# A change to a kernel

A Trainium2 kernel in raw Bass. Each change is traced through the code before it is run; then its result is given, and at the end why.

## The inputs

From the reference program:

~~~python
kernel_name = 'mk_macaron_d1_jaxref_r8_7ffc76'
~~~

The reference program's inputs, by name, type and shape:

~~~text
L0_attn_up_x: float32 [4, 1024, 128]
L0_attn_W_up: float32 [128, 256]
L0_attn_b_up: float32 [256]
L0_attn_conv_w: float32 [128, 3]
L0_attn_conv_b: float32 [128]
L0_attn_W_delta: float32 [128, 128]
L0_attn_b_delta: float32 [128]
L0_attn_W_B: float32 [128, 64]
L0_attn_b_B: float32 [64]
L0_attn_W_C: float32 [128, 64]
L0_attn_b_C: float32 [64]
L0_attn_A_log: float32 [128, 64]
L0_attn_D_skip: float32 [128]
L0_attn_W_down: float32 [128, 128]
L0_attn_b_down: float32 [128]
L0_ffn_gate_w: float32 [64, 128]
L0_ffn_gate_bias: float32 [64]
L0_ffn_Wg: float32 [64, 88, 128]
L0_ffn_Wu: float32 [64, 88, 128]
L0_ffn_Wd: float32 [64, 128, 88]
L0_ffn_Sg: float32 [176, 128]
L0_ffn_Su: float32 [176, 128]
L0_ffn_Sd: float32 [128, 176]
~~~

## The kernel

This version passes the check below. Parts that the changes do not touch are left out, as marked.

~~~python
from contextlib import ExitStack
import concourse.bass as bass
from concourse import mybir
F32 = mybir.dt.float32
F16 = mybir.dt.float16
ALU = mybir.AluOpType
ACT = mybir.ActivationFunctionType
AX_X = mybir.AxisListType.X
ds = bass.ds
P = 128
BATCH, SEQ = 4, 1024
TOKENS = BATCH * SEQ
BLK = 512
NBLK = TOKENS // BLK
HALVES = SEQ // BLK
SUB = BLK // P
HSLOTS = 4
HLAG = 3
PREP = 20
MAGIC = 0x5F3759DF
NEWTON = 3
STATE = 64
CH = P // 2
PAIRS = STATE // 2
SCANS = 2 * PAIRS
SLOTS = 4
YLAG = 3
TAPS = 3
EXPERTS, INNER, SHARED = 64, 88, 176
# ... lines 30 to 42 left out
V_UPL, V_UPR, V_TAP, V_CONV, V_DELTA, V_B, V_C, V_SKIP, V_DOWN = 0, 1, 2, 5, 6, 7, 8, 9, 10
NVEC = 11
def macaron(nc, x_in, w_up, w_delta, w_b2, w_c2, w_down, vecs_in, a_log, gate_wt, gate_bias,
            wg_in, wu_in, wd_in, wd_last, row_of_expert_in, states_in, fold_in, eye_in, eye16_in, out):
    ctx = ExitStack()
    with ctx:
# ... lines 49 to 58 left out
        F2 = sb("F2", [P, BATCH * (SEQ + TAPS - 1)])
        F3 = sb("F3", [P, TOKENS])
        F4 = sb("F4", [P, TOKENS])
        xh = F1[:, :].bitcast(F16)
        rwt = F2[:, :].bitcast(F16)
# ... lines 64 to 66 left out
        gate = F4
        bs = sb("b_halves", [P, TOKENS], F16)
# ... lines 69 to 76 left out
        decay = [arena[:, k * SEQ:(k + 1) * SEQ] for k in range(2)]
        c_row = [arena[:, (2 + k) * SEQ:(3 + k) * SEQ] for k in range(2)]
        state = [arena[:, (4 + k) * SEQ:(5 + k) * SEQ] for k in range(SLOTS)]
        w_up_sb, w_delta_sb, w_b_sb, w_c_sb = [state[-1][:, lo * P:hi * P] for lo, hi in ((0, 2), (2, 3), (3, 4), (4, 5))]
        w_down_sb = sb("w_down_sb", [P, P])
        vecs = sb("vecs", [P, NVEC])
        a_neg = sb("a_neg", [P, STATE])
        gate_w_sb = sb("gate_w_sb", [P, EXPERTS])
        gate_b_sb = sb("gate_b_sb", [P, EXPERTS])
# ... lines 86 to 92 stand in the diff
        cf, bf = cs[:, :].bitcast(F32), bs[:, :].bitcast(F32)
        cent, sq, xn = [cf[:, k * BLK:(k + 1) * BLK] for k in range(3)]
        sqs = [cf[:, k * BLK:(k + 1) * BLK] for k in range(2)]
# ... lines 96 to 109 stand in the diff
        s_states = sem("states_loaded")
        s_again = sem("tables_loaded_again")
        s_stage = [sem(f"stage_loaded{k}") for k in range(4)]
        s_split = sem("weights_split")
        s_const = sem("constants_set")
        s_aneg = sem("a_neg_ready")
        s_out = sem("out_stored")
        s_mean, s_cent, s_sq, s_var, s_rstd, s_rstd_ps, s_xn = map(sem, (
# ... lines 118 to 121 left out
        s_xhi, s_xlo = sem("x_high"), sem("x_low")
        s_logit, s_expo, s_rwp, s_rwt_ps, s_rwt = map(sem, (
            "logits_ready", "exp_ready", "routing_ready", "routing_transposed", "routing_stored"))
        s_vec = sem("vector_chain")
        s_g, s_u, s_rw, s_silu, s_prod, s_hid, s_hhi, s_hlo, s_dn, s_xadd = map(sem, (
# ... lines 127 to 133 left out
        s_taps = sem("conv_chain")
        s_pad = sem("left_padded")
        s_rep, s_back = [sem(f"replicated{k}") for k in range(2)], [sem(f"x_back{k}") for k in range(2)]
        s_bps, s_cps, s_dec, s_crow, s_dbx, s_scan, s_term, s_yacc, s_skip, s_gated = map(sem, (
            "b_spread", "c_spread", "decay_ready", "c_copied", "dbx_ready", "scan_done", "term_ready",
            "term_added", "y_skip", "gated_ready"))
        s_mix, s_xmix = sem("mixer_rows"), sem("x_mixed")
        s_pass = sem("passed")
        s_whi = sem("weight_highs_made")
        CREDIT = {s_cent: 1, s_silu: 2, s_prod: 2, s_hid: 2, s_hlo: 2, s_dn: HSLOTS, s_xadd: 1, s_xlo: 1,
                  s_lsb: 2, s_gate: 2, s_rel: 2, s_bl: 4, s_dl: 1, s_scan: 2, s_crow: 1, s_term: 4,
                  s_yacc: SLOTS, s_skip: 1, s_xmix: 2, s_x1: 1, s_vec: 1, m_cent: 2, m_var: 2, m_norm: 2}
        def done(s, i):
            return CREDIT[s] + i + 1
        chunks = []
        for w, src, n in ((wg, wg_in, ROWS // 3), (wu, wu_in, ROWS // 3), (wd, wd_in, (TILES - 1) * P // 3)):
            for c in range(3):
                chunks.append((w, c * n, n, src[:, c * n:(c + 1) * n], P))
        chunks.append((wd, (TILES - 1) * P, P, wd_last, LAST))
        stage_of = [(F3, 0), (F3, 2048), (F4, 0), (F4, 2048)]
        def stage(c):
# ... lines 155 to 161 stand in the diff
        def _(sp):
            for k in range(4):
                w = TOKENS // 4
                sp.dma_start(x[:, k * w:(k + 1) * w], x_in[:, k * w:(k + 1) * w]).then_inc(s_x, 16)
            for dst, src in ((gate_w_sb[:, :], gate_wt), (gate_b_sb[:, :], gate_bias), (eye16, eye16_in),
                             (eye[:, :], eye_in), (row_of_expert, row_of_expert_in), (vecs[:, :], vecs_in),
                             (a_neg[:, :], a_log), (fold[:, :], fold_in), (w_down_sb[:, :], w_down),
                             (w_up_sb, w_up), (w_delta_sb, w_delta), (w_b_sb, w_b2), (w_c_sb, w_c2)):
                sp.dma_start(dst, src).then_inc(s_small, 16)
            for c, (w, at, n, src, rows) in enumerate(chunks):
                if c >= 4:
                    sp.wait_ge(s_split, c - 4 + 1)
                sp.dma_start(stage(c), src).then_inc(s_stage[c % 4], 16)
            sp.dma_start(states_sb[:, :], states_in).then_inc(s_states, 16)
            def store(layer):
                with sp.Fori(0, NBLK) as blk:
                    sp.wait_ge(s_xadd, done(s_xadd, layer * NBLK + blk))
                    sp.dma_start(out[:, ds(blk * BLK, BLK)], x[:, ds(blk * BLK, BLK)]).then_inc(s_out, 16)
            store(0)
            sp.wait_ge(s_out, 16 * NBLK)
            up, lo, hi = slice(CH, P), slice(0, CH), slice(CH, P)
            for b in range(BATCH):
                at = slice(b * SEQ, (b + 1) * SEQ)
                sp.wait_ge(s_dxs, HALVES * (b + 1))
                if b >= 2:
                    sp.wait_ge(s_scan, done(s_scan, (b - 1) * SCANS - 1))
                for src, dst in zip((delta, dx), upper[b % 2]):
                    sp.dma_start(dst[lo, :], src[up, at]).then_inc(s_rep[b % 2], 16)
                    sp.dma_start(dst[hi, :], src[up, at]).then_inc(s_rep[b % 2], 16)
                sp.wait_ge(s_rep[b % 2], REP * (b // 2) + 16 * 4)
# ... lines 192 to 204 stand in the diff
        NCONST = 8
        @block.tensor
        def _(pe):
            for s in (s_dn, s_yacc, m_var):
                pe.sem_inc(s, CREDIT[s])
            def mm(dst, lhsT, rhs, start=True, stop=True):
                return pe.matmul(dst, lhsT, rhs, start=start, stop=stop)
            def column_of_rstd(t):
# ... lines 213 to 237 stand in the diff
            def weight_rows(blk, n):
                pe.wait_ge(s_rwt, n + 1)
                if not (isinstance(n, int) and n == 0):
                    pe.wait_ge(s_hid, done(s_hid, n * TILES - (TILES - ROUTED_TILES) - 1))
                mm(bank[:, 4, :], row_of_expert, rwt[:, ds(blk * BLK, BLK)]).then_inc(s_rw, 1)
            def rows(blk, j, u, k):
# ... lines 244 to 249 left out
                pe.wait_ge(s_silu, u + 1)
                product(bank[:, k, :], wg).then_inc(s_g, 1)
                pe.wait_ge(s_prod, u + 1)
                product(bank[:, 2 + k, :], wu).then_inc(s_u, 1)
            def down(j, u, slot, start=False, stop=False):
                pe.wait_ge(s_hlo, done(s_hlo, u))
                wh, wl = wd[0][:, ds(j * P, P)], wd[1][:, ds(j * P, P)]
                mm(bank[:, 6, :], wh, hid_hi[slot], start, False)
# ... lines 258 to 267 stand in the diff
                def tiles(blk, last=False):
                    u = base + blk * TILES
                    def step(q, j, k, start=False):
                        rows(blk, q + j, u + q + j, j % 2)
# ... lines 272 to 277 stand in the diff
                        step(0, HSLOTS + place, place)
                        if not last:
                            prepare(place, blk + 1, layer * NBLK + blk + 1)
                    with pe.Fori(1 + PREP // HSLOTS, ROUTED_TILES // HSLOTS) as q:
                        for k in range(HSLOTS):
                            step(HSLOTS * q, k, k)
# ... lines 284 to 287 left out
                    for k in range(HLAG):
                        if not last:
                            if k == 0:
                                weight_rows(blk + 1, layer * NBLK + blk + 1)
                                pe.wait_ge(s_xlo, done(s_xlo, layer * NBLK + blk + 1))
                            rows(blk + 1, k, u + TILES + k, k % 2)
                        j = TILES - HLAG + k
                        down(j, u + j, j % HSLOTS if j < ROUTED_TILES else HSLOTS + j - ROUTED_TILES,
                             stop=(k == HLAG - 1))
                weight_rows(0, layer * NBLK)
# ... lines 298 to 306 stand in the diff
                    for t in range(SUB):
                        i = mm(bank[:, 2, ds(n * SUB + t, 1)], sqs[k][:, t * P:(t + 1) * P], mean_w[:, :])
                    i.then_inc(m_var, 1)
                for k in range(2):
                    mm(bank[:, k, :], mean_w[:, :].broadcast_to([P, P]), x[:, k * BLK:(k + 1) * BLK]).then_inc(m_mean, 1)
                with pe.Fori(0, NBLK // 2 - 1) as n:
                    for k in range(2):
                        variance(2 * n + k, k)
                        pe.wait_ge(m_cent, 2 * n + k + 3)
                        mm(bank[:, k, :], mean_w[:, :].broadcast_to([P, P]), x[:, ds((2 * n + k + 2) * BLK, BLK)]).then_inc(m_mean, 1)
# ... lines 317 to 324 left out
                pe.wait_ge(m_norm, done(m_norm, NBLK - 1))
                with pe.Fori(0, BATCH) as b:
                    for h in range(HALVES):
                        n = b * HALVES + h
                        src = normed[:, ds(b * SEQ + h * BLK, BLK)]
                        pe.wait_ge(s_lsb, n + 1)
                        mm(bank[:, h, :], w_up_sb[:, 0:P], src).then_inc(s_l, 1)
                        pe.wait_ge(s_gate, n + 1)
                        mm(bank[:, 2 + h, :], w_up_sb[:, P:2 * P], src).then_inc(s_r, 1)
                pe.wait_ge(s_lsb, done(s_lsb, NBLK - 1))
                pe.wait_ge(s_gate, done(s_gate, NBLK - 1))
                with pe.Fori(0, BATCH) as b:
                    for h in range(HALVES):
                        n = b * HALVES + h
                        src = conv_x[:, ds(b * SEQ + h * BLK, BLK)]
                        pe.wait_ge(s_x1, done(s_x1, b))
                        pe.wait_ge(s_rel, n + 1)
                        mm(bank[:, h, :], w_delta_sb, src).then_inc(s_zd, 1)
                        pe.wait_ge(s_bl, 2 * n + 1)
                        mm(bank[:, 2 + h, :], w_b_sb, src).then_inc(s_zb, 1)
                        pe.wait_ge(s_bl, 2 * n + 2)
                        mm(bank[:, 4 + h, :], w_c_sb, src).then_inc(s_zc, 1)
                pe.wait_ge(s_bl, done(s_bl, 2 * NBLK - 1))
                pe.wait_ge(s_rel, done(s_rel, NBLK - 1))
                def add(u, k, b=None, stop=False):
                    if b is not None:
                        pe.wait_ge(s_skip, b + 1)
                    pe.wait_ge(s_term, done(s_term, u))
                    to_y = fold[:, CH:] if k % 2 == 0 else fold[:, 0:P]
                    for h in range(HALVES):
                        i = mm(bank[:, 6 + h, :], to_y, state[k][:, h * BLK:(h + 1) * BLK], b is not None, stop)
                        if h == HALVES - 1:
                            i.then_inc(s_yacc, 1)
                        yield
                def spread(b, p, stack, first, ready):
                    sel = states_sb[:, ds(2 * CH * p, 2 * CH)]
# ... lines 361 to 367 stand in the diff
                    spread(b, p, bs, 2 * k, s_bps)
# ... lines 369 to 377 stand in the diff
                    over = [] if b == 0 else [add(u - YLAG + k, (SLOTS - YLAG + k) % SLOTS, stop=(k == YLAG - 1))
# ... lines 379 to 403 stand in the diff
            for s in (s_silu, s_lsb, s_gate, s_rel, s_crow, s_x1):
                act.sem_inc(s, CREDIT[s])
            def prepare(place, blk, r):
                if place == AT_SQUARE:
                    act.wait_ge(s_cent, r + 1)
                    act.activation(sq, cent, ACT.Square).then_inc(s_sq, 1)
                if place == AT_TANH:
# ... lines 411 to 420 stand in the diff
                act.wait_ge(s_prod, u + 1)
                act.activation(silu_g[k], bank[:, k, :], ACT.Silu, scale=1.0 / WS).then_inc(s_silu, 1)
            def high(u, k, slot):
                act.wait_ge(s_hid, done(s_hid, u))
                act.wait_ge(s_dn, u + 1)
# ... lines 426 to 432 stand in the diff
                        act.wait_ge(s_stage[c % 4], 16 * (c // 4 + 1))
                        act.activation(w[0][0:rows, at:at + n], stage(c), ACT.Copy, scale=WS).then_inc(s_whi, 1)
                base = layer * NBLK * TILES
                def tiles(blk, last=False):
                    u = base + blk * TILES
                    for j in range(HSLOTS + PREP):
# ... lines 439 to 456 left out
            def mixer():
                with act.Fori(0, NBLK // 2) as n:
                    for k in range(2):
                        act.wait_ge(m_cent, done(m_cent, 2 * n + k))
                        act.wait_ge(m_var, 2 * n + k + 1)
                        act.activation(sqs[k], normed[:, ds((2 * n + k) * BLK, BLK)], ACT.Square).then_inc(m_sq, 1)
                act.wait_ge(s_pad, 1)
                with act.Fori(0, BATCH) as b:
                    for h in range(HALVES):
                        n = b * HALVES + h
                        act.wait_ge(s_l, n + 1)
                        act.activation(left[:, ds(b * (SEQ + TAPS - 1) + TAPS - 1 + h * BLK, BLK)], bank[:, h, :],
                                       ACT.Identity, bias=vecs[:, V_UPL:V_UPL + 1]).then_inc(s_lsb, 1)
                    for h in range(HALVES):
                        n = b * HALVES + h
                        act.wait_ge(s_r, n + 1)
                        act.activation(gate[:, ds(b * SEQ + h * BLK, BLK)], bank[:, 2 + h, :], ACT.Silu,
                                       bias=vecs[:, V_UPR:V_UPR + 1]).then_inc(s_gate, 1)
                    act.wait_ge(s_conv, b + 1)
                    act.activation(conv_x[:, ds(b * SEQ, SEQ)], state[2], ACT.Silu,
                                   bias=vecs[:, V_CONV:V_CONV + 1]).then_inc(s_x1, 1)
                act.preload_act_table_set("natural_log_exp_and_others")
                act.activation(a_neg[:, :], a_neg[:, :], ACT.Exp).then_inc(s_aneg, 1)
                with act.Fori(0, BATCH) as b:
                    for h in range(HALVES):
# ... lines 482 to 486 left out
                        act.activation(decay[0][:, 0:BLK], bank[:, h, :], ACT.Abs, bias=bias).then_inc(s_abs, 1)
                        act.wait_ge(s_abs, n + 1)
                        act.activation(decay[0][:, 0:BLK], decay[0][:, 0:BLK], ACT.Exp, scale=-1.0).then_inc(s_e, 1)
                        act.wait_ge(s_e, n + 1)
                        act.activation(decay[0][:, 0:BLK], decay[0][:, 0:BLK], ACT.Ln, bias=1.0).then_inc(s_sp, 1)
                        act.activation(decay[1][:, 0:BLK], bank[:, h, :], ACT.Relu, bias=bias).then_inc(s_rel, 1)
                        act.wait_ge(s_zb, n + 1)
                        act.activation(bs[:, ds(at, BLK)], bank[:, 2 + h, :], ACT.Identity,
                                       bias=vecs[:, V_B:V_B + 1]).then_inc(s_bh, 1)
                        act.wait_ge(s_zc, n + 1)
                        act.activation(cs[:, ds(at, BLK)], bank[:, 4 + h, :], ACT.Identity,
# ... lines 498 to 517 stand in the diff
            mixer()
            ffn(1)
        @block.vector
        def _(dve):
            for s in (s_vec, m_cent, m_norm, s_prod, s_hid, s_xadd, s_bl, s_dl, s_scan, s_skip, s_xmix):
                dve.sem_inc(s, CREDIT[s])
            def newton(chained, var_ps, n):
                v, a, y = var_t[:, 0:n], tmp_t[:, 0:n], rstd_t[:, 0:n]
                I32 = mybir.dt.int32
                chained(lambda: dve.tensor_scalar(v, var_ps, EPS, None, ALU.add))
                chained(lambda: dve.tensor_scalar(a.bitcast(I32), v.bitcast(I32), 1, None, ALU.logical_shift_right))
                chained(lambda: dve.tensor_scalar(y.bitcast(I32), a.bitcast(I32), -1.0, float(MAGIC), ALU.mult, ALU.add))
                for _ in range(NEWTON):
# ... lines 531 to 547 stand in the diff
                        lo = first + count * (place - at) // places
                        hi = first + count * (place - at + 1) // places
                        chain(r, lo, hi)
            def chain(r, lo, hi):
                n = [0]
                def chained(make, bare=False):
                    if lo <= n[0] < hi:
                        dve.wait_ge(s_vec, r * CHAIN + n[0] + 1)
                        if n[0] == 0:
                            dve.wait_ge(s_var, r + 1)
                        if n[0] == NEWTON_STEPS:
                            dve.wait_ge(s_expo, r + 1)
                        if bare:
                            dve.sem_inc(s_pass, 1)
                        make().then_inc(s_vec, 1)
                    n[0] += 1
                def tt(o, a, b, op):
                    chained(lambda: dve.tensor_tensor(o, a, b, op))
                def each(make):
                    def all_tiles():
                        for t in range(SUB):
# ... lines 569 to 575 stand in the diff
                tt(c3, s3, gate_b_sb[:, :].unsqueeze(1).broadcast_to([P, SUB, EXPERTS]), ALU.add)
                cg = choice.rearrange("p (g e) -> p g e", g=NG)
                h4 = hi4.rearrange("p (g e) -> p g e", g=NG)
                l4 = lo4.rearrange("p (g e) -> p g e", g=NG)
                n2 = mn.rearrange("p (g e) -> p g e", g=NG)
                m2 = ml.rearrange("p (g e) -> p g e", g=NG)
# ... lines 582 to 608 left out
                for last, ready in ((NEWTON_STEPS, s_rstd), (CHAIN, s_rwp)):
                    if lo < last <= hi:
                        dve.wait_ge(s_vec, r * CHAIN + last + 1)
                        dve.sem_inc(ready, 1)
            def hidden(u, k, block=None, routed=True):
                dve.wait_ge(s_silu, done(s_silu, u))
                dve.wait_ge(s_u, u + 1)
                dve.scalar_tensor_tensor(prod[k], bank[:, 2 + k, :], 1.0 / WS, silu_g[k], ALU.mult, ALU.mult)\
                    .then_inc(s_prod, 1)
                dve.wait_ge(s_prod, done(s_prod, u))
                dve.wait_ge(s_hlo, u + 1)
                if block is not None:
                    dve.wait_ge(s_rw, block + 1)
                if routed:
                    dve.tensor_tensor(hid[k], prod[k], bank[:, 4, :], ALU.mult).then_inc(s_hid, 1)
# ... lines 624 to 632 stand in the diff
                                                 ALU.mult, ALU.subtract).then_inc(s_split, 1)
                base = layer * NBLK * TILES
                def tiles(blk, last=False):
                    u = base + blk * TILES
                    for j in range(HLAG, HSLOTS + PREP):
                        hidden(u + j, j % 2)
# ... lines 639 to 645 left out
                    if not last:
                        for k in range(HLAG):
                            hidden(u + TILES + k, k % 2, layer * NBLK + blk + 1 if k == 0 else None)
                    dve.wait_ge(s_dn, done(s_dn, u + TILES - 1))
                    xb = x[:, ds(blk * BLK, BLK)]
                    dve.scalar_tensor_tensor(xb, bank[:, 6, :], 0.5 / (WS * WS), xb, ALU.mult, ALU.add)\
# ... lines 652 to 660 stand in the diff
                with dve.Fori(0, NBLK // 2) as n:
                    for k in range(2):
                        at = ds((2 * n + k) * BLK, BLK)
                        dve.wait_ge(m_mean, 2 * n + k + 1)
                        dve.tensor_tensor(normed[:, at], x[:, at], bank[:, k, :], ALU.subtract).then_inc(m_cent, 1)
                count = [0]
                def chained(make):
                    make().then_inc(m_newton, 1)
                    count[0] += 1
                    dve.wait_ge(m_newton, count[0])
                dve.wait_ge(m_var, done(m_var, NBLK - 1))
                newton(chained, bank[:, 2, 0:NBLK * SUB], NBLK * SUB)
                dve.sem_inc(m_rstd, 1)
                for n in range(NBLK):
                    at = slice(n * BLK, (n + 1) * BLK)
                    dve.wait_ge(m_rstd_ps, n + 1)
                    dve.tensor_tensor(normed[:, at], normed[:, at], bank[:, 4 + n % 2, :], ALU.mult).then_inc(m_norm, 1)
                dve.wait_ge(s_pad, 1)
                with dve.Fori(0, BATCH) as b:
                    tap = [left[:, ds(b * (SEQ + TAPS - 1) + k, SEQ)] for k in range(TAPS)]
                    w = [vecs[:, V_TAP + k:V_TAP + k + 1] for k in range(TAPS)]
                    dve.wait_ge(s_lsb, done(s_lsb, b * HALVES + HALVES - 1))
                    dve.tensor_scalar(state[0], tap[0], w[0], None, ALU.mult).then_inc(s_taps, 1)
                    dve.wait_ge(s_taps, 2 * b + 1)
                    dve.scalar_tensor_tensor(state[1], tap[1], w[1], state[0], ALU.mult, ALU.add).then_inc(s_taps, 1)
                    dve.wait_ge(s_taps, 2 * b + 2)
                    dve.wait_ge(s_x1, b + 1)
                    dve.scalar_tensor_tensor(state[2], tap[2], w[2], state[1], ALU.mult, ALU.add).then_inc(s_conv, 1)
                dve.wait_ge(s_aneg, 1)
                dve.tensor_scalar(a_neg[:, :], a_neg[:, :], -1.0, None, ALU.mult).then_inc(s_aneg, 1)
                with dve.Fori(0, BATCH) as b:
                    for h in range(HALVES):
# ... lines 693 to 701 left out
                        for dst, hi_done, bk, v in ((bs, s_bh, 2, V_B), (cs, s_ch, 4, V_C)):
                            part = dst[low, ds(at, BLK)]
                            dve.wait_ge(hi_done, n + 1)
                            dve.scalar_tensor_tensor(part, bank[low, bk + h, :], vecs[low, v:v + 1], part,
                                                     ALU.add, ALU.subtract).then_inc(s_bl, 1)
                def split(ap):
                    return ap.rearrange("p (h t) -> p h t", h=HALVES)
                def pair(b, p, k):
                    n = b * PAIRS + p
                    parts = (dx[:, b * SEQ:(b + 1) * SEQ], upper[b % 2][1])
                    pairs_b = bank[:, 2 * k:2 * k + 2, :]
                    dbx = (bank[:, 2 - 2 * k:4 - 2 * k, :], pairs_b)
                    dve.wait_ge(s_bps, n + 1)
                    dve.wait_ge(s_scan, 2 * n + 2)
                    for c in range(2):
                        dve.tensor_tensor(dbx[c], pairs_b, split(parts[c]), ALU.mult).then_inc(s_dbx, 1)
                    for c in range(2):
                        u = 2 * n + c
                        dve.wait_ge(s_dbx, u + 1)
                        dve.wait_ge(s_dec, u + 1)
                        dve.wait_ge(s_yacc, u + 1)
                        dve.tensor_tensor_scan(state[2 * k + c], decay[c], dbx[c].rearrange("p h t -> p (h t)"),
                                               0.0, ALU.mult, ALU.add).then_inc(s_scan, 1)
                def finish(b):
                    at = b * SEQ
                    dve.wait_ge(s_yacc, done(s_yacc, b * SCANS + SCANS - 1))
# ... lines 728 to 730 left out
                    dve.wait_ge(s_skip, done(s_skip, b))
                    dve.tensor_tensor(gate[:, ds(at, SEQ)], gate[:, ds(at, SEQ)], delta[:, ds(at, SEQ)], ALU.mult)\
                        .then_inc(s_gated, 1)
                for b in range(BATCH):
                    dve.wait_ge(s_rep[b % 2], REP * (b // 2 + 1))
                    for k in range(2):
# ... lines 737 to 755 stand in the diff
            ffn(0)
            mixer()
            ffn(1)
        @block.gpsimd
        def _(pool):
            pool.sem_inc(s_xlo, CREDIT[s_xlo])
            pool.sem_inc(s_hlo, CREDIT[s_hlo])
            pool.sem_inc(s_term, CREDIT[s_term])
            pool.memset(mean_w[:, :], 1.0 / P).then_inc(s_const, 1)
            pool.memset(gscore[:, :, GROUPS:], PAD).then_inc(s_const, 1)
            for w in wg + wu:
# ... lines 767 to 777 stand in the diff
                    pool.tensor_tensor(hid_lo[slot], hid[k], hid_hi[slot], ALU.subtract).then_inc(s_hlo, 1)
                def tiles(blk, last=False):
                    u = base + blk * TILES
                    before = 1 + (AT_TANH + 2) // HSLOTS
                    with pool.Fori(0, before) as q:
                        for k in range(HSLOTS):
                            low(u + HSLOTS * q + k, k % 2, k)
                    if not last:
                        prepare(blk + 1, layer * NBLK + blk + 1)
                    with pool.Fori(before, ROUTED_TILES // HSLOTS) as q:
                        for k in range(HSLOTS):
# ... lines 789 to 805 stand in the diff
    import numpy as np
    import concourse.bacc as bacc
    from concourse.bass_utils import run_bass_kernel_spmd as run
    a = {k.split("_", 2)[2]: np.asarray(v) for k, v in inputs.items()}
    pairs = INNER // 2
    rows = lambda w: w.reshape(EXPERTS, pairs, 2, P).transpose(1, 0, 2, 3).reshape(-1, P)
# ... lines 812 to 816 left out
    row_of_expert = np.repeat(np.eye(EXPERTS, dtype=np.float16), 2, axis=1)
# ... lines 818 to 850 left out
~~~

## The check

Each version is built for the chip and then run in the instruction-level simulator with its race detector on. The run must end, and the outputs must be finite and agree with the reference within bounds. A version can fail by a data race, a semaphore race, a deadlock, NaN or inf, wrong values, a read of memory that it has not written, or a refusal by the build. The simulator fills memory that was never written with NaN and refuses most reads of bytes that still belong to an earlier tile.

## Change 1, to the kernel above

~~~diff
--- before.py
+++ after.py
@@ -86,7 +86,7 @@
         states_sb = sb("states_sb", [P, STATE * CH], F16)
         fold = sb("fold", [P, 3 * CH])
         eye = sb("eye", [P, P])
-        eye16, row_of_expert = [state[2][:, k * P // 2:(k + 1) * P // 2].bitcast(F16) for k in range(2)]
+        eye16, row_of_expert = [F2[:, 2 * SEQ + k * P // 2:2 * SEQ + (k + 1) * P // 2].bitcast(F16) for k in range(2)]
         mean_w = sb("mean_w", [P, 1])
         NE = SUB * EXPERTS
         NG = SUB * GROUPS
@@ -96,14 +96,14 @@
         expo, score, choice, rest = [bf[:, k * NE:(k + 1) * NE] for k in range(4)]
         hi4, lo4 = [bf[:, (4 * NE + k * NG * 4):(4 * NE + (k + 1) * NG * 4)] for k in range(2)]
         mn, ml = [bf[:, (5 * NE + k * NG * 2):(5 * NE + (k + 1) * NG * 2)] for k in range(2)]
-        rwp = bs[:, 12 * NE:14 * NE].rearrange("p (t e) -> p t e", t=SUB)
-        top8, gleft, gmask = [bf[:, 7 * NE + a:7 * NE + b] for a, b in ((0, 16 * SUB), (16 * SUB, 28 * SUB), (28 * SUB, 36 * SUB))]
+        rwp = choice.bitcast(F16).rearrange("p (t e) -> p t e", t=SUB)
+        top8, gleft, gmask = [expo[:, a * SUB:b * SUB] for a, b in ((0, 16), (16, 28), (28, 36))]
         top8 = top8.rearrange("p (k t e) -> p k t e", k=2, t=SUB)
         gleft = gleft.rearrange("p (t g) -> p t g", t=SUB)
         gscore = sb("gscore", [P, SUB, GPAD])
         denom = sb("denom", [P, SUB])
         nt = NBLK * SUB
-        var_t, tmp_t, rstd_t = [bf[:, 7 * NE + 36 * SUB + k * nt:7 * NE + 36 * SUB + (k + 1) * nt] for k in range(3)]
+        var_t, tmp_t, rstd_t = [bf[:, 5 * NE + 4 * NG + k * nt:5 * NE + 4 * NG + (k + 1) * nt] for k in range(3)]
         bank = ctx.enter_context(nc.psum_tensor("bank", [P, 8, BLK], F32))
         s_x = sem("x_loaded")
         s_small = sem("small_loaded")
@@ -155,7 +155,11 @@
             buf, at = stage_of[c % 4]
             return buf[0:chunks[c][4], at:at + chunks[c][2]]
         AT_MEAN, AT_CENT, AT_SQUARE, AT_VAR, AT_NEWTON, AT_SPREAD, AT_NORM, AT_LOGITS, AT_TANH, AT_ROUTE = \
-            0, 1, 1, 2, 3, 6, 7, 8, 8, 9
+            0, 1, 1, 3, 4, 7, 8, 9, 9, 10
+        EARLY = PAIRS - PREP - NBLK // 2
+        NEWTON_STEPS = 3 + 3 * NEWTON
+        ROUTE_STEPS = 27
+        CHAIN = NEWTON_STEPS + ROUTE_STEPS
         REP = 16 * 6
         block = ctx.enter_context(nc.Block())
         @block.sync
@@ -192,13 +196,12 @@
                 for src in (delta, dx):
                     sp.dma_start(src[hi, at], src[0:CH, at]).then_inc(s_rep[b % 2], 16)
             for k in range(2):
-                if k == 1:
-                    sp.wait_ge(s_yacc, done(s_yacc, BATCH * SCANS - 2))
-                    for dst, src in ((eye16, eye16_in), (row_of_expert, row_of_expert_in)):
-                        sp.dma_start(dst, src).then_inc(s_again, 16)
                 sp.wait_ge(s_scan, done(s_scan, (BATCH - 1 + k) * SCANS - 1))
                 part = slice(k * TOKENS // 2, (k + 1) * TOKENS // 2)
                 sp.dma_start(x[:, part], out[:, part]).then_inc(s_back[k], 16)
+                if k == 0:
+                    for dst, src in ((eye16, eye16_in), (row_of_expert, row_of_expert_in)):
+                        sp.dma_start(dst, src).then_inc(s_again, 16)
             store(1)
             sp.wait_ge(s_out, 2 * 16 * NBLK)
         SMALL = 16 * 13
@@ -213,25 +216,25 @@
                 return rstd_t[:, t:t + 1].broadcast_to([P, P])
             def prepare(place, blk, r):
                 if place == AT_MEAN:
-                    mm(bank[:, 7, :], mean_w[:, :].broadcast_to([P, P]), x[:, ds(blk * BLK, BLK)]).then_inc(s_mean, 1)
+                    mm(bank[:, 5, :], mean_w[:, :].broadcast_to([P, P]), x[:, ds(blk * BLK, BLK)]).then_inc(s_mean, 1)
                 if place == AT_VAR:
                     pe.wait_ge(s_sq, r + 1)
                     for t in range(SUB):
-                        i = mm(bank[:, 7, t:t + 1], sq[:, t * P:(t + 1) * P], mean_w[:, :])
+                        i = mm(bank[:, 5, t:t + 1], sq[:, t * P:(t + 1) * P], mean_w[:, :])
                     i.then_inc(s_var, 1)
                 if place == AT_SPREAD:
                     pe.wait_ge(s_rstd, r + 1)
                     for t in range(SUB):
-                        i = mm(bank[:, 7, t * P:(t + 1) * P], column_of_rstd(t), eye[:, :])
+                        i = mm(bank[:, 5, t * P:(t + 1) * P], column_of_rstd(t), eye[:, :])
                     i.then_inc(s_rstd_ps, 1)
                 if place == AT_LOGITS:
                     pe.wait_ge(s_xn, r + 1)
                     for t in range(SUB):
-                        i = mm(bank[:, 7, t * EXPERTS:(t + 1) * EXPERTS], xn[:, t * P:(t + 1) * P], gate_w_sb[:, :])
+                        i = mm(bank[:, 5, t * EXPERTS:(t + 1) * EXPERTS], xn[:, t * P:(t + 1) * P], gate_w_sb[:, :])
                     i.then_inc(s_logit, 1)
                 if place == PREP:
                     pe.wait_ge(s_rwp, r + 1)
-                    dst = bank[:, 7, 0:BLK // 2].bitcast(F16)
+                    dst = bank[:, 5, 0:BLK // 2].bitcast(F16)
                     for t in range(SUB):
                         i = pe.transpose(dst[:, t * P:(t + 1) * P], rwp[:, t, :], eye16)
                     i.then_inc(s_rwt_ps, 1)
@@ -258,10 +261,12 @@
                 mm(bank[:, 6, :], wh, hid_lo[slot], False, False)
                 mm(bank[:, 6, :], wl, hid_hi[slot], False, stop).then_inc(s_dn, 1)
             def ffn(layer):
-                for place in range(PREP + 1):
-                    if layer == 1 and place == PREP:
-                        pe.wait_ge(s_again, 16 * 2)
-                    prepare(place, 0, layer * NBLK)
+                if layer == 0:
+                    for place in range(PREP):
+                        prepare(place, 0, 0)
+                else:
+                    pe.wait_ge(s_again, 16 * 2)
+                prepare(PREP, 0, layer * NBLK)
                 if layer == 0:
                     pe.wait_ge(s_split, len(chunks))
                 base = layer * NBLK * TILES
@@ -272,6 +277,8 @@
                         d = q + j - HLAG
                         if start:
                             pe.wait_ge(s_xadd, layer * NBLK + blk + 1)
+                            if layer == 1:
+                                pe.wait_ge(s_xmix, done(s_xmix, NBLK - 1))
                         down(d, u + d, (k - HLAG) % HSLOTS, start=start)
                     step(0, HLAG, HLAG, start=True)
                     for place in range(PREP):
@@ -298,9 +305,16 @@
                 pe.wait_ge(s_xlo, done(s_xlo, layer * NBLK))
                 for k in range(HLAG):
                     rows(0, k, base + k, k % 2)
+                if layer == 1:
+                    pe.wait_ge(s_gated, BATCH)
+                    for m in range(NBLK // 2, NBLK):
+                        pe.wait_ge(s_xmix, m + 1)
+                        mix(m, 6 + m % 2)
                 with pe.Fori(0, NBLK - 1) as blk:
                     tiles(blk)
                 tiles(NBLK - 1, last=True)
+            def mix(m, to):
+                mm(bank[:, to, :], w_down_sb[:, :], gate[:, m * BLK:(m + 1) * BLK]).then_inc(s_mix, 1)
             def mixer():
                 def variance(n, k):
                     pe.wait_ge(m_sq, n + 1)
@@ -361,7 +375,7 @@
                     for h in range(HALVES):
                         i = mm(bank[:, first + h, :], sel, stack[:, ds(b * SEQ + h * BLK, BLK)])
                     i.then_inc(ready, 1)
-                def pair(b, p, k, adds):
+                def pair(b, p, k, adds, early=None):
                     n = b * PAIRS + p
                     halves = [step for one in adds for step in (one,) * HALVES]
                     pe.wait_ge(s_scan, 2 * n + 1)
@@ -369,9 +383,27 @@
                     for one in halves[:2]:
                         next(one)
                     pe.wait_ge(s_crow, n + 1)
+                    r, mixes = NBLK, NBLK // 2
+                    if early is not None:
+                        if 0 < early <= mixes:
+                            pe.wait_ge(s_xmix, done(s_xmix, early - 1))
+                        for place, read, count in ((AT_MEAN, s_cent, done(s_cent, r)),
+                                                   (AT_VAR, s_vec, done(s_vec, r * CHAIN)),
+                                                   (AT_SPREAD, s_xn, r + 1), (AT_LOGITS, s_expo, r + 1)):
+                            if early - mixes - 2 == place:
+                                pe.wait_ge(read, count)
                     spread(b, p, cs, 4, s_cps)
                     for one in halves[2:]:
                         next(one)
+                    if early is not None:
+                        place = early - mixes - 1
+                        if early < mixes or place in (AT_MEAN, AT_VAR, AT_SPREAD, AT_LOGITS):
+                            pe.wait_ge(s_crow, done(s_crow, n))
+                        if early < mixes:
+                            pe.wait_ge(s_gated, early // HALVES + 1)
+                            mix(early, 5)
+                        elif place >= 0:
+                            prepare(place, 0, r)
                 pe.wait_ge(s_states, 16)
                 for b in range(BATCH):
                     u = b * SCANS
@@ -379,25 +411,23 @@
                                               for k in range(YLAG)]
                     pair(b, 0, 0, over[:2])
                     pair(b, 1, 1, over[2:] + [add(u, 0, b)])
-                    with pe.Fori(1, PAIRS // 2) as q:
+                    def adds(q, k):
+                        return [add(u + SLOTS * q + 2 * k - YLAG + j, (2 * k - YLAG + j) % SLOTS) for j in range(2)]
+                    with pe.Fori(1, (PAIRS if b < BATCH - 1 else EARLY) // 2) as q:
                         for k in range(2):
-                            pair(b, 2 * q + k, k, [add(u + SLOTS * q + 2 * k - YLAG + j, (2 * k - YLAG + j) % SLOTS)
-                                                   for j in range(2)])
+                            pair(b, 2 * q + k, k, adds(q, k))
+                    if b == BATCH - 1:
+                        for p in range(EARLY, PAIRS):
+                            pair(b, p, p % 2, adds(p // 2, p % 2), p - EARLY)
                 for k in range(YLAG):
                     for _ in add(BATCH * SCANS - YLAG + k, (SLOTS - YLAG + k) % SLOTS, stop=(k == YLAG - 1)):
                         pass
-                with pe.Fori(0, BATCH) as b:
-                    for h in range(HALVES):
-                        pe.wait_ge(s_gated, b + 1)
-                        pe.wait_ge(s_xmix, b * HALVES + h + 1)
-                        mm(bank[:, h, :], w_down_sb[:, :], gate[:, ds(b * SEQ + h * BLK, BLK)]).then_inc(s_mix, 1)
             pe.wait_ge(s_x, 64)
             pe.wait_ge(s_small, SMALL)
             pe.wait_ge(s_const, NCONST)
             ffn(0)
             pe.wait_ge(s_xadd, NBLK + 1)
             mixer()
-            pe.wait_ge(s_xmix, 2 + NBLK)
             ffn(1)
         @block.scalar
         def _(act):
@@ -411,10 +441,10 @@
                     act.wait_ge(s_xn, r + 1)
                     act.activation(xh[:, ds(blk * BLK, BLK)], xn, ACT.Copy).then_inc(s_xhi, 1)
                     act.wait_ge(s_logit, r + 1)
-                    act.activation(expo, bank[:, 7, 0:NE], ACT.Tanh, scale=0.5).then_inc(s_expo, 1)
+                    act.activation(expo, bank[:, 5, 0:NE], ACT.Tanh, scale=0.5).then_inc(s_expo, 1)
                 if place == PREP:
                     act.wait_ge(s_rwt_ps, r + 1)
-                    act.activation(rwt[:, ds(blk * BLK, BLK)], bank[:, 7, 0:BLK // 2].bitcast(F16), ACT.Copy)\
+                    act.activation(rwt[:, ds(blk * BLK, BLK)], bank[:, 5, 0:BLK // 2].bitcast(F16), ACT.Copy)\
                         .then_inc(s_rwt, 1)
             def silu(u, k):
                 act.wait_ge(s_g, u + 1)
@@ -426,7 +456,7 @@
                 act.activation(hid_hi[slot], hid[k], ACT.Copy).then_inc(s_hhi, 1)
             def ffn(layer):
                 act.preload_act_table_set("silu_and_others")
-                for place in range(PREP + 1):
+                for place in range(PREP + 1) if layer == 0 else (PREP,):
                     prepare(place, 0, layer * NBLK)
                 if layer == 0:
                     for c, (w, at, n, src, rows) in enumerate(chunks):
@@ -498,20 +528,27 @@
                                        bias=vecs[:, V_C:V_C + 1]).then_inc(s_ch, 1)
                 act.wait_ge(s_aneg, 2)
                 act.wait_ge(s_dl, 1 + NBLK)
+                act.preload_act_table_set("exp_and_others")
                 for b in range(BATCH):
                     parts = (delta[:, b * SEQ:(b + 1) * SEQ], upper[b % 2][0])
                     act.wait_ge(s_rep[b % 2], REP * (b // 2 + 1))
-                    with act.Fori(0, PAIRS // 2) as q:
+                    def pair(p, k):
+                        n = b * PAIRS + p
+                        for c in range(2):
+                            act.wait_ge(s_scan, 2 * n + c + 1)
+                            act.activation(decay[c], parts[c], ACT.Exp, scale=a_neg[:, ds(c * PAIRS + p, 1)])\
+                                .then_inc(s_dec, 1)
+                        act.wait_ge(s_cps, n + 1)
+                        act.wait_ge(s_term, 2 * n + 2)
+                        act.activation(c_row[k].rearrange("p (h t) -> p h t", h=HALVES), bank[:, 4:6, :],
+                                       ACT.Copy).then_inc(s_crow, 1)
+                    with act.Fori(0, (PAIRS if b < BATCH - 1 else EARLY) // 2) as q:
                         for k in range(2):
-                            n = b * PAIRS + 2 * q + k
-                            for c in range(2):
-                                act.wait_ge(s_scan, 2 * n + c + 1)
-                                act.activation(decay[c], parts[c], ACT.Exp,
-                                               scale=a_neg[:, ds(c * PAIRS + 2 * q + k, 1)]).then_inc(s_dec, 1)
-                            act.wait_ge(s_cps, n + 1)
-                            act.wait_ge(s_term, 2 * n + 2)
-                            act.activation(c_row[k].rearrange("p (h t) -> p h t", h=HALVES), bank[:, 4:6, :],
-                                           ACT.Copy).then_inc(s_crow, 1)
+                            pair(2 * q + k, k)
+                    if b == BATCH - 1:
+                        for p in range(EARLY, PAIRS):
+                            pair(p, p % 2)
+                            prepare(p - EARLY - NBLK // 2 - 1, 0, NBLK)
             act.wait_ge(s_small, SMALL)
             act.wait_ge(s_const, NCONST)
             ffn(0)
@@ -531,17 +568,14 @@
                     chained(lambda: dve.tensor_tensor(a, y, y, ALU.mult))
                     chained(lambda: dve.scalar_tensor_tensor(a, a, -0.5, v, ALU.mult, ALU.mult))
                     chained(lambda: dve.scalar_tensor_tensor(y, a, 1.5, y, ALU.add, ALU.mult))
-            NEWTON_STEPS = 3 + 3 * NEWTON
-            ROUTE_STEPS = 27
-            CHAIN = NEWTON_STEPS + ROUTE_STEPS
             def prepare(place, blk, r):
                 if place == AT_CENT:
                     dve.wait_ge(s_mean, r + 1)
-                    dve.tensor_tensor(cent, x[:, ds(blk * BLK, BLK)], bank[:, 7, :], ALU.subtract).then_inc(s_cent, 1)
+                    dve.tensor_tensor(cent, x[:, ds(blk * BLK, BLK)], bank[:, 5, :], ALU.subtract).then_inc(s_cent, 1)
                 if place == AT_NORM:
                     dve.wait_ge(s_rstd_ps, r + 1)
                     dve.wait_ge(s_xlo, r + 1)
-                    dve.tensor_tensor(xn, cent, bank[:, 7, :], ALU.mult).then_inc(s_xn, 1)
+                    dve.tensor_tensor(xn, cent, bank[:, 5, :], ALU.mult).then_inc(s_xn, 1)
                 for first, count, at, places in ((0, NEWTON_STEPS, AT_NEWTON, AT_SPREAD - AT_NEWTON),
                                                  (NEWTON_STEPS, ROUTE_STEPS, AT_ROUTE, PREP - AT_ROUTE)):
                     if at <= place < at + places:
@@ -569,7 +603,7 @@
                             i = make(t)
                         return i
                     chained(all_tiles, bare=True)
-                newton(chained, bank[:, 7, 0:SUB], SUB)
+                newton(chained, bank[:, 5, 0:SUB], SUB)
                 chained(lambda: dve.tensor_scalar(score, expo, 0.5, 0.5, ALU.mult, ALU.add))
                 s3 = score.rearrange("p (t e) -> p t e", t=SUB)
                 c3 = choice.rearrange("p (t e) -> p t e", t=SUB)
@@ -624,9 +658,9 @@
                 else:
                     dve.tensor_scalar(hid[k], prod[k], WS, None, ALU.mult).then_inc(s_hid, 1)
             def ffn(layer):
-                for place in range(PREP + 1):
-                    prepare(place, 0, layer * NBLK)
                 if layer == 0:
+                    for place in range(PREP):
+                        prepare(place, 0, 0)
                     for c, (w, at, n, src, rows) in enumerate(chunks):
                         dve.wait_ge(s_whi, c + 1)
                         dve.scalar_tensor_tensor(w[1][0:rows, at:at + n], stage(c), WS, w[0][0:rows, at:at + n],
@@ -652,9 +686,18 @@
                         .then_inc(s_xadd, 1)
                 for k in range(HLAG):
                     hidden(base + k, k % 2, layer * NBLK if k == 0 else None)
+                if layer == 1:
+                    dve.wait_ge(s_back[1], 16)
+                    for m in range(NBLK // 2, NBLK):
+                        mix(m, 6 + m % 2)
                 with dve.Fori(0, NBLK - 1) as blk:
                     tiles(blk)
                 tiles(NBLK - 1, last=True)
+            def mix(m, source):
+                xb = x[:, m * BLK:(m + 1) * BLK]
+                dve.wait_ge(s_mix, m + 1)
+                dve.scalar_tensor_tensor(xb, bank[:, source, :], vecs[:, V_DOWN:V_DOWN + 1], xb, ALU.add, ALU.add)\
+                    .then_inc(s_xmix, 1)
             def mixer():
                 lp = left[:, :].rearrange("p (b t) -> p b t", b=BATCH)
                 dve.memset(lp[:, :, 0:TAPS - 1], 0.0).then_inc(s_pad, 1)
@@ -737,19 +780,18 @@
                         pair(b, k, k)
                     if b > 0:
                         finish(b - 1)
-                    with dve.Fori(1, PAIRS // 2) as q:
+                    with dve.Fori(1, (PAIRS if b < BATCH - 1 else EARLY) // 2) as q:
                         for k in range(2):
                             pair(b, 2 * q + k, k)
+                    if b == BATCH - 1:
+                        dve.wait_ge(s_back[0], 16)
+                        for p in range(EARLY, PAIRS):
+                            pair(b, p, p % 2)
+                            if p < EARLY + NBLK // 2:
+                                mix(p - EARLY, 5)
+                            else:
+                                prepare(p - EARLY - NBLK // 2, 0, NBLK)
                 finish(BATCH - 1)
-                for k in range(2):
-                    dve.wait_ge(s_back[k], 16)
-                    with dve.Fori(k * NBLK // 4, (k + 1) * NBLK // 4) as b:
-                        for h in range(HALVES):
-                            n = b * HALVES + h
-                            xb = x[:, ds(n * BLK, BLK)]
-                            dve.wait_ge(s_mix, n + 1)
-                            dve.scalar_tensor_tensor(xb, bank[:, h, :], vecs[:, V_DOWN:V_DOWN + 1], xb, ALU.add, ALU.add)\
-                                .then_inc(s_xmix, 1)
             dve.wait_ge(s_x, 64)
             dve.wait_ge(s_small, SMALL)
             dve.wait_ge(s_const, NCONST)
@@ -767,11 +809,11 @@
                 pool.memset(w[:, ROWS:], 0.0).then_inc(s_const, 1)
             for w in wd:
                 pool.memset(w[:, (TILES - 1) * P:], 0.0).then_inc(s_const, 1)
+            def prepare(blk, r):
+                pool.wait_ge(s_xhi, r + 1)
+                pool.tensor_tensor(xh[:, ds(blk * BLK + TOKENS, BLK)], xn, xh[:, ds(blk * BLK, BLK)],
+                                   ALU.subtract).then_inc(s_xlo, 1)
             def ffn(layer):
-                def prepare(blk, r):
-                    pool.wait_ge(s_xhi, r + 1)
-                    pool.tensor_tensor(xh[:, ds(blk * BLK + TOKENS, BLK)], xn, xh[:, ds(blk * BLK, BLK)],
-                                       ALU.subtract).then_inc(s_xlo, 1)
                 base = layer * NBLK * TILES
                 def low(u, k, slot):
                     pool.wait_ge(s_hhi, u + 1)
@@ -789,17 +831,23 @@
                             low(u + HSLOTS * q + k, k % 2, k)
                     for j in range(ROUTED_TILES, TILES):
                         low(u + j, j % 2, HSLOTS + j - ROUTED_TILES)
-                prepare(0, layer * NBLK)
+                if layer == 0:
+                    prepare(0, 0)
                 with pool.Fori(0, NBLK - 1) as blk:
                     tiles(blk)
                 tiles(NBLK - 1, last=True)
             ffn(0)
-            with pool.Fori(0, BATCH * SCANS // SLOTS) as q:
-                for k in range(SLOTS):
-                    u = SLOTS * q + k
-                    pool.wait_ge(s_crow, done(s_crow, 2 * q + k // 2))
-                    pool.wait_ge(s_scan, done(s_scan, u))
-                    pool.tensor_tensor(state[k], state[k], c_row[k // 2], ALU.mult).then_inc(s_term, 1)
+            def terms(first, last):
+                with pool.Fori(first, last) as q:
+                    for k in range(SLOTS):
+                        u = SLOTS * q + k
+                        pool.wait_ge(s_crow, done(s_crow, 2 * q + k // 2))
+                        pool.wait_ge(s_scan, done(s_scan, u))
+                        pool.tensor_tensor(state[k], state[k], c_row[k // 2], ALU.mult).then_inc(s_term, 1)
+            ready = ((BATCH - 1) * PAIRS + EARLY + NBLK // 2 + AT_TANH + 1) // 2 + 1
+            terms(0, ready)
+            prepare(0, NBLK)
+            terms(ready, BATCH * PAIRS // 2)
             ffn(1)
 _OUT = (P, TOKENS)
 def kernel(**inputs):
~~~

### Trace

1. Hunks in order.
- `eye16`/`row_of_expert` move from `state[2]` to F2 columns 2048..2175.
- `rwp` moves onto `choice`, `top8/gleft/gmask` onto `expo`, and `var_t/tmp_t/rstd_t` to `5*NE + 4*NG`.
- AT_* places shift; EARLY is added, and NEWTON_STEPS, ROUTE_STEPS and CHAIN are hoisted.
- SP reloads the two tables after the first x half, under an earlier wait.
- PE: the prepare bank goes 7 to 5; layer 1 runs only `prepare(PREP)`; `s_xmix` waits are added; mixes 4..7 go to banks 6/7 in `ffn(1)`, mixes 0..3 to bank 5 in the last batch.
- ACT: bank 5, a preload of exp_and_others, and `pair` with interleaved prepare.
- DVE: bank 5 and `mix`, with prepare interleaved. Pool: `prepare` moves between two `terms` runs.

2. Constants: EARLY = 32-20-4 = 8, so the unrolled pairs are p = 8..31, early = 0..23. DVE does mix 0..3 at early 0..3, then place = early-4 (0..19). PE and ACT use place = early-5 (up to 18). CHAIN = 12+27 = 39. ROUTE spans places 10..19, so DVE place 19 finishes the chain and raises `s_rwp`; dropping DVE place 20 loses nothing.

3. Bank 5 against `spread(b, p, cs, 4, s_cps)`, which fills banks 4 and 5. At early 0, n=104, PE spreads, then waits `s_crow` done(104)=106, meaning ACT has copied pair 104, then waits `s_gated` 1 and writes bank 5. At early 1 it waits `s_xmix` done(0)=3 (credit 2 plus one mix) before spreading again. Early 4 waits done(3)=6. Each mix read is therefore closed before the overwrite.

4. The same for prepare. MEAN is at early 5; DVE place 1 is at early 5; PE early 6 has 6-4-2=0 and waits `s_cent`. VAR is at early 8, DVE newton place 4 at early 8, and PE early 9 waits `s_vec` done(8*39), the first newton operation, which is the only one reading `var_ps`. SPREAD is at early 12, NORM on DVE at early 12, and PE early 13 waits `s_xn` 9. LOGITS is at early 14, Tanh on ACT at early 14, and PE early 15 waits `s_expo` 9. All four bank reads precede the next spread. Each write also waits `s_crow` done(n), so ACT is not reading bank 5.

5. Can this cycle? At early 14 DVE finishes pair 22, then place 10 waits `s_expo` 9. ACT gives it after its own pair 22, from `s_logit`. PE gives that after `s_xn`, raised at DVE early 12. No party needs DVE's pair 23. ACT's square at early 6 needs the cent of early 5; PE's VAR at early 8 needs that square. DVE at early 12 waits `s_rstd_ps`, from PE early 12, which needs `s_rstd` from place 6, DVE early 10. No loop appears.

6. Pool: ready = (96+8+4+9+1)//2+1 = 60, so q = 0..59 covers pairs up to 119, local 23, early 15. Pool then waits `s_xhi` 9, raised by ACT at early 14, before its Tanh. ACT pair 22 needs `s_term` for pair 20 only. PE's adds at p=24 need terms of pair 22 and the first of pair 23, already issued. Pool resumes at pair 24.

7. Does early prepare overwrite live b/c rows? `cent, sq, xn` take fp32 columns 0..1535 of `cf`, which are fp16 columns 0..3071, batches 0..2. Batch 3 is 3072..4095. In `bf`, live columns start at 6*NE=1536. `rwp` no longer sits at 12*NE..14*NE, which is batch 3. With eight groups (`gmask` is 8*SUB wide), NG=32: `var_t` begins at 1408 and the three of 32 end at 1504. Clear.

8. `top8` on `expo`: `score` reads `expo` as the first route step; later steps wait `s_vec` one by one. The next Tanh needs `s_logit`, hence the next newton, hence the finished chain. `rwp` on `choice`: the next `choice` write needs the next `s_expo`, behind logits that PE issues after the transposes, and matmuls complete in order. Whether the final steps read `choice` while writing `rwp` is in omitted lines.

9. F2 tables: `rwt` uses fp16 columns 0..4095, fp32 0..2047; the tables start at 2048, so they are disjoint. In layer 0 the left-pad memset hits column 2052, but DVE reaches it after its last `s_dn` wait, after every `weight_rows`. The reload happens at batch 2's last scan. Columns 2048..2175 are batch 2's columns of whichever array lives in F2. If that is `dx`, its last reader has finished. If it were `delta`, `finish(2)`, which runs after batch 3's pairs 0 and 1, would still use it. The definitions of `dx`, `delta` and `conv_x` are left out; the printed lines show no conflict.

10. `xh` block 0 writes F1 fp32 0..255 and, as the low part, 2048..2303. `xn` comes at DVE early 12, after `finish(2)` on the same queue with semaphore chains, so batch 2 users are finished. `finish(3)` uses columns 3072 and up.

11. x: half 0 is reloaded under the same scan wait as before; DVE waits `s_back[0]` before mix 0, and PE's MEAN follows `s_xmix` done(3). Half 1 is guarded by `s_back[1]` in `ffn(1)`.

12. Entry to `ffn(1)`, where `pe.wait_ge(s_xmix, 2 + NBLK)` disappeared. The final adds wait `s_term` for unit 255; Pool had waited `s_crow` for pair 127 and scan 255. So banks 0..5 are free before the transposes and rows. Tables are covered by `s_again` 32. Banks 6/7: `s_gated` 4 means `finish(3)` read them. mix(4) waits 5, mix(6) waits 7=done(4), mix(7) waits 8=done(5). The first `down` waits done(7)=10 before bank 6. DVE runs hidden 0..2 and then mixes 4..7; PE issues rows 0..2 before its mixes. The orders match.

13. ACT tables: exp_and_others holds Exp and Tanh, and the Trainium skill puts cheap functions such as copy in every set; silu_and_others is loaded again at `ffn(1)`. Square's membership is not stated there, though the back end places a load where needed.

14. Layer 0 with TANH at 9: Pool's `before` = 1+11//4 = 3, twelve lows (0..11). `hidden(13)` needs `s_hlo` of 11, and place 9 is at j=13. That fits exactly.

15. No fault is established. The riskiest new access is the reload into F2 2048..2175, closed by the batch 2 scan wait provided F2 holds `dx`; next is bank 5 sharing, closed by `s_crow` and the four read waits. The forecast is a pass, with the hidden buffer aliases as the remaining doubt.

Verdict before the run: it passes the check (chance of passing: 76 in 100).

### Result

The version deadlocked.

~~~text
DeadlockException: Deadlock detected!
simulate(): machine quiescent with 40 timeline(s) still parked — deadlock:
  core 0 I-143: parked on SemWait { wait: SyncWait { sync_type: semaphore, id: 174, ant_name: Some("scan_done"), wait_mode: sem_ge_imm, wait_value: Some(258), wait_reg: None }, receive_overhead_ns: 0 }
  core 0 I-1981: parked on SemWait { wait: SyncWait { sync_type: semaphore, id: 113, ant_name: Some("centred"), wait_mode: sem_ge_imm, wait_value: Some(10), wait_reg: None }, receive_overhead_ns: 29 }
  core 0 I-4295: parked on SemWait { wait: SyncWait { sync_type: semaphore, id: 170, ant_name: Some("c_spread"), wait_mode: sem_ge_imm, wait_value: Some(111), wait_reg: None }, receive_overhead_ns: 4 }
[cut]
~~~

## Trying a fix

The message shows PE parked at `centred` >= 10, ACT at `c_spread` >= 111 and SP at `scan_done` >= 258; the rest is cut. The value 111 is n + 1 for n = 110, pair 14 of batch 3, `early` 6. There PE waits `done(s_cent, r)` with r = 8, thus 1 + 8 + 1 = 10, before spreading `cs`. No printed `sem_inc` loop credits `s_cent`, although `CREDIT` lists it. Layer 0 raises it eight times and the early centring once, giving 9. ACT then lacks the spread, and the last scans that SP awaits never come. The new tuple in PE's `pair` set this off. It must ask for nine, as ACT's `s_cent` wait does; real credit would release ACT's `r + 1` wait too soon. The `s_vec` entry is credited, and `s_xn` and `s_expo` already use `r + 1`.

~~~diff
--- before.py
+++ after.py
@@ -388,5 +388,5 @@
                         if 0 < early <= mixes:
                             pe.wait_ge(s_xmix, done(s_xmix, early - 1))
-                        for place, read, count in ((AT_MEAN, s_cent, done(s_cent, r)),
+                        for place, read, count in ((AT_MEAN, s_cent, r + 1),
                                                    (AT_VAR, s_vec, done(s_vec, r * CHAIN)),
                                                    (AT_SPREAD, s_xn, r + 1), (AT_LOGITS, s_expo, r + 1)):
~~~

The ninth `s_cent` increment comes at DVE `early` 5, so PE at `early` 6 passes with 9, and only once the bank 5 read is over. The later waits add up: `s_vec` 314 with its credit, `s_xn` 9, `s_expo` 9 and `s_xmix` 10. What the deadlock may have hidden is a race in the left-out aliases, chiefly the table reload into F2 and the early writes of `xh`. That remains the main doubt, but a pass is likelier. Chance of passing: 82 in 100.

The patched version passed the check.

The run confirms that a count of nine lets PE go on and that no second fault shows in the simulator; the patched version was not run on a chip. The patch cures the fault and gives up no overlap and no part of the change. The aliases feared in the forecast raised no race in this run. The entry `s_cent: 1` in `CREDIT` remains, though no printed line uses it after the patch, and could mislead a later `done(s_cent, ...)`, so it is worth removing.

## Why change 1 failed

A credit is real only if some engine issues it: `done` adds the `CREDIT` entry whether or not a `sem_inc` stands behind it. The rule comes from the code's arithmetic. Before the change, the one printed wait on `s_cent` was ACT's, written without `done`, so the dead entry did no harm. A chip would hang too, since the Trainium skill's "Debugging Trainium Hangs" names unsatisfiable semaphore waits as a cause (not run).

The trace in hindsight. Step 4 fell short at "PE early 6 has 6-4-2=0 and waits `s_cent`". The sentence is true and finds the right place but the step never computed the value, although step 3 did so for `s_xmix` and step 4 itself named the `s_xn` count. Evaluating `done(s_cent, 8)` and searching the `sem_inc` calls of the four engines for `s_cent` would have shown the mismatch.

Step 5, "No loop appears", looked only at which engine needs which event. It did not test which increment reaches each count, and with the printed count its answer is false. The tenth `s_cent` increment is DVE's centring of block 1 in `ffn(1)`, which waits for `s_mean` from a matmul that PE issues only after this wait.

Step 15 then ranked the sharing of bank 5 as closed by "the four read waits", one of which could not pass. The patched version keeps all four, with the first count corrected.

To carry over. When a change adds a wait through a helper that includes an initial credit, check that an engine actually issues that semaphore's credit, then compare the required number with all increments that can precede the wait.
